# Rebalancing the residual adds between Vector and GpSimd, reordering the opening loads and projections, and moving the first half-row write-back earlier

A Trainium2 kernel in raw Bass, reviewed for correctness before it was run.

## The reference

~~~python
import numpy as np
import jax
import jax.numpy as jnp
def _softmax(x, axis=-1):
    return jax.nn.softmax(x, axis=axis)
def _gelu(x):
    return jax.nn.gelu(x, approximate=True)
def _silu(x):
    return jax.nn.silu(x)
def _sigmoid(x):
    return jax.nn.sigmoid(x)
def _layernorm(x, axis=-1, eps=1e-05):
    m = jnp.mean(x, axis=axis, keepdims=True)
    v = jnp.var(x, axis=axis, keepdims=True)
    return (x - m) / jnp.sqrt(v + eps)
def _scatter_add(tgt, idx, src, axis=0):
    return tgt.at[idx].add(src)
def _segment_sum(src, seg, n):
    return jax.ops.segment_sum(src, seg, n)
kernel_name = 'mk_xattn_seq_d1_seqx_r2_4e2fd5'
def setup_inputs(seed: int=0):
    np.random.seed(seed)
    _w = jnp.asarray
    def _rec_inputs():
        import jax
        import jax.numpy as jnp
        _rk = jax.random.key(seed)
        x = 7.22e-05 + 1 * jax.random.normal(jax.random.fold_in(_rk, 1), (32, 512, 512), jnp.float32)
        _lenS = 512 - jax.random.randint(jax.random.fold_in(_rk, 7), (32,), 0, max(1, 512 // 4) + 1, jnp.int32)
        _lenS2 = 512 - jax.random.randint(jax.random.fold_in(_rk, 8), (32,), 0, max(1, 512 // 4) + 1, jnp.int32)
        _ctx_1024P = jax.random.normal(jax.random.fold_in(_rk, 11), (32, 16, 512), jnp.float32)
        _ctx_1024c = jax.random.dirichlet(jax.random.fold_in(_rk, 511), 0.3 * jnp.ones((16,), jnp.float32), (32, 512))
        _ctx_1024t = jnp.einsum('bsk,bkd->bsd', _ctx_1024c, _ctx_1024P)
        _ctx_1024t = _ctx_1024t * jax.lax.rsqrt(jnp.mean(jnp.square(_ctx_1024t)) + 1e-12) * 0.953939
        ctx_1024 = 4.13588e-05 + 0.999923 * (_ctx_1024t + 0.3 * jax.random.normal(jax.random.fold_in(_rk, 611), (32, 512, 512), jnp.float32))
        return (x, ctx_1024)
    x, ctx_1024 = _rec_inputs()
    def _L0_xattn_setup():
        import jax, jax.numpy as jnp
        import numpy as np
        NH = 16
        key = jax.random.key(seed)
        ks = jax.random.split(key, 5)
        B, N, D = (4, 1024, 512)
        return {'tgt': jax.random.normal(ks[0], (B, N, D), dtype=jnp.float32), 'memory': jax.random.normal(ks[1], (B, N, D), dtype=jnp.float32), 'Wq': jax.random.normal(ks[2], (D, D), dtype=jnp.float32) * (1.0 / np.sqrt(D)), 'Wk': jax.random.normal(ks[3], (D, D), dtype=jnp.float32) * (1.0 / np.sqrt(D)), 'Wv': jax.random.normal(ks[4], (D, D), dtype=jnp.float32) * (1.0 / np.sqrt(D))}
    _L0_xattn_all = _L0_xattn_setup()
    _L0_xattn_in = {k: v for k, v in _L0_xattn_all.items() if k in ('Wq', 'Wk', 'Wv')}
    del _L0_xattn_all
    return {'x': x, 'ctx_1024': ctx_1024, 'L0_xattn_Wq': _L0_xattn_in['Wq'], 'L0_xattn_Wk': _L0_xattn_in['Wk'], 'L0_xattn_Wv': _L0_xattn_in['Wv']}
def reference(x, ctx_1024, L0_xattn_Wq, L0_xattn_Wk, L0_xattn_Wv):
    import jax
    import jax.numpy as jnp
    def _L0_xattn_ref(tgt, memory, Wq, Wk, Wv):
        import jax, jax.numpy as jnp
        import numpy as np
        NH = 16
        B, N, D = tgt.shape
        dk = D // NH
        scale = 1.0 / np.sqrt(dk)
        q = (tgt @ Wq.T).reshape(B, N, NH, dk).transpose(0, 2, 1, 3)
        k = (memory @ Wk.T).reshape(B, N, NH, dk).transpose(0, 2, 1, 3)
        v = (memory @ Wv.T).reshape(B, N, NH, dk).transpose(0, 2, 1, 3)
        scores = jnp.einsum('bhqd,bhkd->bhqk', q, k) * scale
        probs = jax.nn.softmax(scores, axis=-1)
        att = jnp.einsum('bhqk,bhkd->bhqd', probs, v)
        att = att.transpose(0, 2, 1, 3).reshape(B, N, D)
        tgt2 = att[0]
        return tgt + tgt2
    x = _L0_xattn_ref(x, ctx_1024, L0_xattn_Wq, L0_xattn_Wk, L0_xattn_Wv)
    return x
_drawn_inputs = setup_inputs
def setup_inputs(seed=0):
    import zlib
    import numpy as np
    out = dict(_drawn_inputs(seed))
    spreads = {}
    factors = {}
    for name, (base, spread) in spreads.items():
        noise = np.random.default_rng([zlib.crc32(name.encode()), seed]).standard_normal(out[name].shape)
        drawn = base * np.exp(spread * noise) if base else spread * noise
        out[name] = jnp.asarray(drawn.astype(out[name].dtype))
    for name, factor in factors.items():
        out[name] = (out[name] * factor).astype(out[name].dtype)
    return out
~~~

## The kernel before

This version passed the check below.

~~~python
from contextlib import ExitStack
import concourse.bass as bass
from concourse import mybir
F32 = mybir.dt.float32
F32R = mybir.dt.float32r
ALU = mybir.AluOpType
ACT = mybir.ActivationFunctionType
AX_X = mybir.AxisListType.X
P = 128
HEADS = 16
DK = 32
HPG = P // DK
BPG = 4
def cross_attention_add(nc, x, ctx, wq, wk, wv, out):
    B, N, D = x.shape
    T = N // P
    C = D // P
    HG = HEADS // HPG
    G = B // BPG
    RING = G - 1
    HALF = D // 2
    HALF_HEADS, HALF_GROUPS = HEADS // 2, HG // 2
    AHEAD = 3
    MAX_AHEAD = 2
    S_BANKS = AHEAD + 1
    FIRST_BACK = 1
    PT_SLOTS = HPG + 2
    Q_SLOTS = 2 * HPG
    WARM_UP = 8
    SCALE = float(DK) ** -0.5
    HI, LO = 0, 1
    PASSES = ((HI, HI), (HI, LO), (LO, HI))
    DVE_GROUPS = (0, 2, 4, 6)
    POOL_GROUPS = (1, 3, 5, 7)
    assert T == 4 and C == 4 and HG == 4 and N == 512 and D == HEADS * DK
    x_rows = x.rearrange("b (j p) d -> p j b d", p=P)
    out_rows = out.rearrange("b (j p) d -> p j b d", p=P)
    with ExitStack() as stack:
        def sb(name, shape, dtype=F32, where=stack):
            return where.enter_context(nc.sbuf_tensor(name, shape, dtype))
        def sem(name):
            return stack.enter_context(nc.semaphore(name))
        x_first = sb("x_first", [P, T, BPG, D])
        CTX_RAW, WV_RAW, X0_T, WK_T, W_T, CTX_T = RING - 3, RING - 2, RING - 1, RING + 1, RING + 3, RING + 5
        with ExitStack() as early:
            sb("x_slots", [P, X0_T, BPG, D], where=early)
            x0_t = sb("x0_t", [P, 2, C, N], F32R, where=early)
            wk_t = sb("wk_t", [P, 2, C, D], F32R, where=early)
            w_t = sb("w_t", [P, 2, C, D], F32R, where=early)
            ctx_t = sb("ctx_t", [P, 2, C, N], F32R, where=early)
            wq_raw = sb("wq_raw", [P, C, D], where=early)
            wk_raw = sb("wk_raw", [P, C, D], where=early)
        ring = sb("ring", [P, 2 * RING, BPG, D])
        probs = sb("probs", [P, 2, N])
        probs_t = sb("probs_t", [P, PT_SLOTS, T, P])
        ctx_raw, wv_raw = ring[:, CTX_RAW, :, :], ring[:, WV_RAW, :, :]
        ident = sb("ident", [P, P])
        q_t = sb("q_t", [P, HG, N])
        q_diag = sb("q_diag", [P, 2, Q_SLOTS, P], F32R)
        k_t = sb("k_t", [P, 2, HG, N], F32R)
        v = sb("v", [P, T, D])
        att_t = sb("att_t", [P, HG, P])
        att = sb("att", [P, D])
        neg_max = sb("neg_max", [P, HEADS])
        row_sum = sb("row_sum", [P, HEADS])
        recip = sb("recip", [P, HEADS])
        bank = stack.enter_context(nc.psum_tensor("bank", [P, 8, 512], F32))
        PT_BANK, ATT_T_BANK, ATT_BANK = S_BANKS, S_BANKS + 2, S_BANKS + 3
        att_t_ps = bank[:, ATT_T_BANK, :].rearrange("p (g n) -> p g n", g=HG)
        att_ps = bank[:, ATT_BANK, :]
        ctx_loaded, wk_loaded, x0_loaded, wq_loaded, wv_loaded = (
            sem(n) for n in ("ctx_loaded", "wk_loaded", "x0_left_loaded", "wq_first_loaded", "wv_loaded"))
        wq_rest_loaded, x0_right_loaded = sem("wq_rest_loaded"), sem("x0_right_loaded")
        first_loaded, first_rest_loaded = sem("first_loaded"), sem("first_rest_loaded")
        loaded = [None] + [sem(f"loaded{g}") for g in range(1, G)]
        added = [sem(f"added{g}") for g in range(G)]
        stored = [sem(f"stored{g}") for g in range(G)]
        ident_ready, q_zeroed = sem("ident_ready"), sem("q_zeroed")
        bank_filled, dve_evacuated, act_evacuated = sem("bank_filled"), sem("dve_evacuated"), sem("act_evacuated")
        q_hi_ready, q_lo_ready = sem("q_hi_ready"), sem("q_lo_ready")
        scores_ready, max_ready, exp_ready = sem("scores_ready"), sem("max_ready"), sem("exp_ready")
        transposed, probs_t_ready = sem("transposed"), sem("probs_t_ready")
        att_t_summed, att_t_ready = sem("att_t_summed"), sem("att_t_ready")
        att_back, recip_ready, att_ready, att_ps_ready = (
            sem("att_back"), sem("recip_ready"), sem("att_ready"), sem("att_ps_ready"))
        STEPS = (["warm up", "wq_t", "warm up", "x0_t", "x0_t", "x0_t", "x0_t", "queries", "wq_t", "wq_t", "queries", "wq_t"]
                 + ["wk_t", "wk_t", "queries", "wk_t", "wk_t", "ctx_t", "queries", "ctx_t", "ctx_t", "ctx_t"]
                 + ["keys", "wv_t", "wv_t", "keys", "wv_t", "wv_t", "keys", "lay out queries", "keys"]
                 + ["values", "values", "first scores", "values", "values"])
        VALUES_BANK = S_BANKS
        EVACUATION = {"queries": "act", "values": "dve"}
        jobs, job_bank, jobs_of, steps = [], [], {}, []
        for what in STEPS:
            if what in ("warm up", "lay out queries", "first scores"):
                steps.append(what)
            else:
                i = len(jobs_of.setdefault(what, []))
                jobs_of[what].append(len(jobs))
                steps.append(len(jobs))
                job_bank.append(VALUES_BANK + i if what == "values" else len(jobs) % 8)
                jobs.append((what, i, EVACUATION.get(what, "split")))
        last_job = {what: numbers[-1] + 1 for what, numbers in jobs_of.items()}
        OPERANDS = {"queries": ("x0_t", "wq_t"), "keys": ("ctx_t", "wk_t"), "values": ("ctx_t", "wv_t")}
        by_act = [how in ("split", "act") for *_, how in jobs]
        by_dve = [how in ("split", "dve") for *_, how in jobs]
        def emptied(eng, n):
            eng.wait_ge(act_evacuated, sum(by_act[:n]))
            eng.wait_ge(dve_evacuated, sum(by_dve[:n]))
        def job_dest(n):
            kind, i, how = jobs[n]
            if how == "split":
                to = {"wq_t": w_t, "x0_t": x0_t, "wk_t": wk_t, "ctx_t": ctx_t, "wv_t": w_t, "keys": k_t}[kind]
                if kind in ("wq_t", "wk_t"):
                    return to[:, HI, :, i * P:(i + 1) * P], to[:, LO, :, i * P:(i + 1) * P]
                return to[:, HI, i, :], to[:, LO, i, :]
            return q_t[:, i, :] if kind == "queries" else v[:, i, :]
        def as_dest(ps, dest):
            return ps.rearrange("p (c n) -> p c n", n=P) if len(dest.shape) == 3 else ps
        def unit(j, half=1):
            return j + half
        def unit_cols(j, half):
            return slice(half * HALF, (half + 1) * HALF) if isinstance(j, int) and j == 0 else slice(0, D)
        def x_slot(j, g, cols=slice(0, D)):
            if g == 0:
                return x_first[:, j, :, cols]
            return ring[:, (j % 2) * RING + (g - 1), :, cols]
        def laid_out_at(more):
            return [h for h in range(HPG // 2, HEADS, HPG) if h + Q_SLOTS < HEADS or more]
        block = stack.enter_context(nc.Block())
        @block.sync
        def _(sp):
            def load(j, g):
                sp.dma_start(x_slot(j, g), x_rows[:, j, g * BPG:(g + 1) * BPG, :]).then_inc(loaded[g], 16)
            def store(j, g, half=1):
                sp.wait_ge(added[g], unit(j, half) + 1)
                cols = unit_cols(j, half)
                sp.dma_start(out_rows[:, j, g * BPG:(g + 1) * BPG, cols], x_slot(j, g, cols)).then_inc(stored[g], 16)
            def reload(j, g):
                sp.wait_ge(stored[g], (unit(j) + 1) * 16)
                sp.wait_ge(loaded[g], (j + 2) * 16)
                load(j + 2, g)
            sp.dma_start(wq_raw[:, 0, :], wq[0:P, :]).then_inc(wq_loaded, 16)
            for cols, loads in ((slice(0, HALF), x0_loaded), (slice(HALF, D), x0_right_loaded)):
                sp.dma_start(x_first[:, :, 0, cols], x_rows[:, :, 0, cols]).then_inc(loads, 16)
            sp.dma_start(wq_raw[:, 1:, :], wq[P:, :].rearrange("(t p) d -> p t d", p=P)).then_inc(wq_rest_loaded, 16)
            for rows, to, loads in ((wk, wk_raw, wk_loaded), (ctx[0], ctx_raw, ctx_loaded), (wv, wv_raw, wv_loaded)):
                sp.dma_start(to[:, :, :], rows.rearrange("(t p) d -> p t d", p=P)).then_inc(loads, 16)
            held_until = {CTX_RAW: last_job["ctx_t"], WV_RAW: last_job["wv_t"], X0_T: last_job["queries"],
                          X0_T + 1: last_job["queries"], WK_T: last_job["keys"], WK_T + 1: last_job["keys"]}
            sp.dma_start(x_first[:, 0, 1:BPG, :], x_rows[:, 0, 1:BPG, :]).then_inc(first_loaded, 16)
            for g in range(1, CTX_RAW + 1):
                load(0, g)
            for j in range(1, T):
                sp.dma_start(x_first[:, j, 1:BPG, :], x_rows[:, j, 1:BPG, :]).then_inc(first_rest_loaded, 16)
            for g in range(CTX_RAW + 1, G):
                sp.wait_ge(bank_filled, held_until[g - 1])
                load(0, g)
            for g in range(1, G):
                sp.wait_ge(bank_filled, held_until.get(RING + g - 1, len(jobs)))
                sp.wait_ge(loaded[g], 16)
                load(1, g)
            for g in range(G):
                store(0, g, 0)
            LAG = 2
            for j in range(2):
                for g in range(G):
                    store(j, g)
                    if g - LAG >= 1:
                        reload(j, g - LAG)
                for g in range(G - LAG, G):
                    reload(j, g)
            with sp.Fori(2, T) as j:
                for g in range(G):
                    store(j, g)
            for g in range(G):
                sp.wait_ge(stored[g], (unit(T - 1) + 1) * 16)
        @block.gpsimd
        def _(pool):
            nc.gpsimd.memset(ident[:, :], 0.0).then_inc(ident_ready, 1)
            pool.wait_ge(ident_ready, 1)
            nc.gpsimd.affine_select(out=ident[:, :], in_=ident[:, :], compare_op=ALU.not_equal, fill=1.0, base=0,
                                    pattern=[[-1, P]], channel_multiplier=1).then_inc(ident_ready, 1)
            nc.gpsimd.memset(q_diag[:, :, :, :].bitcast(F32), 0.0).then_inc(q_zeroed, 1)
            def add_unit(j, half=1):
                cols = unit_cols(j, half)
                pool.wait_ge(att_ready, unit(j, half) + 1)
                for g in POOL_GROUPS:
                    pool.wait_ge(loaded[g], (j + 1) * 16)
                    xs = x_slot(j, g, cols)
                    a = att[:, cols]
                    nc.gpsimd.tensor_tensor(xs, xs, a.unsqueeze(1).to_broadcast([P, BPG, a.shape[1]]),
                                            ALU.add).then_inc(added[g], 1)
            add_unit(0, 0)
            add_unit(0, 1)
            with pool.Fori(1, T) as j:
                add_unit(j)
        @block.tensor
        def _(pe):
            mm = nc.tensor.matmul
            inputs = {("wq_t", 0): wq_loaded, ("wq_t", 1): wq_rest_loaded, ("x0_t", 0): x0_loaded,
                      ("x0_t", C // 2): x0_right_loaded, ("wk_t", 0): wk_loaded, ("ctx_t", 0): ctx_loaded,
                      ("wv_t", 0): wv_loaded}
            raws = {"wq_t": wq_raw, "x0_t": x_first[:, :, 0, :], "wk_t": wk_raw, "ctx_t": ctx_raw, "wv_t": wv_raw}
            def project(n):
                kind, i, _ = jobs[n]
                ps = bank[:, job_bank[n], :]
                if (kind, i) in inputs:
                    pe.wait_ge(inputs[kind, i], 16)
                users = [m + 1 for m in range(n) if job_bank[m] == job_bank[n]]
                if users:
                    emptied(pe, users[-1])
                if kind in raws:
                    for m in range(T):
                        t, c = (i, m) if kind in ("wq_t", "wk_t") else (m, i)
                        last = nc.tensor.transpose(ps[:, m * P:(m + 1) * P], raws[kind][:, t, c * P:(c + 1) * P], ident[:, :])
                else:
                    chunk = slice(i * P, (i + 1) * P)
                    for c in range(C):
                        a_job, b_job = (jobs_of[operand] for operand in OPERANDS[kind])
                        b_job = b_job[c if kind == "values" else i]
                        if i == 0 or c == 0:
                            emptied(pe, max(a_job[c], b_job) + 1)
                        for a, b in PASSES:
                            left, right = {"queries": (w_t[:, a, c, chunk], x0_t[:, b, c, :]),
                                           "keys": (wk_t[:, a, c, chunk], ctx_t[:, b, c, :]),
                                           "values": (ctx_t[:, a, c, chunk], w_t[:, b, c, :])}[kind]
                            last = mm(ps, left, right,
                                      start=(c == 0 and (a, b) == PASSES[0]), stop=(c == C - 1 and (a, b) == PASSES[-1]))
                last.then_inc(bank_filled, 1)
            def scores(j, h):
                g = h // HPG
                if h % HPG == 0:
                    pe.wait_ge(q_lo_ready, j * HG + g + 1)
                for a, b in PASSES:
                    last = mm(bank[:, h % S_BANKS, :], q_diag[:, a, h % Q_SLOTS, :], k_t[:, b, g, :],
                              start=((a, b) == PASSES[0]), stop=((a, b) == PASSES[-1]))
                last.then_inc(scores_ready, 1)
            def weigh_values(j, g):
                pe.wait_ge(probs_t_ready, j * HEADS + (g + 1) * HPG)
                if isinstance(j, int) and j == 0 and g == 0:
                    emptied(pe, len(jobs))
                else:
                    pe.wait_ge(att_t_ready, j * HG + g)
                for t in range(T):
                    for i in range(HPG):
                        h = g * HPG + i
                        last = mm(att_t_ps[i * DK:(i + 1) * DK, g, :], v[:, t, h * DK:(h + 1) * DK],
                                  probs_t[:, h % PT_SLOTS, t, :], start=(t == 0), stop=(t == T - 1),
                                  tile_position=(0, i * DK))
                last.then_inc(att_t_summed, 1)
            def turn_back(j, groups, half=1):
                pe.wait_ge(att_t_ready, j * HG + groups.stop)
                if not (isinstance(j, int) and unit(j, half) == 0):
                    pe.wait_ge(added[DVE_GROUPS[-1]], unit(j, half))
                for g in groups:
                    last = nc.tensor.transpose(att_ps[:, g * P:(g + 1) * P], att_t[:, g, :], ident[:, :])
                last.then_inc(att_back, 1)
            def heads(j, more):
                for h in range(HEADS):
                    pe.wait_ge(exp_ready, j * HEADS + h + 1)
                    for t in range(T):
                        last = nc.tensor.transpose(bank[:, PT_BANK + h % 2, t * P:(t + 1) * P],
                                                   probs[:, h % 2, t * P:(t + 1) * P], ident[:, :])
                    last.then_inc(transposed, 1)
                    if h + AHEAD < HEADS:
                        scores(j, h + AHEAD)
                    elif more:
                        scores(j + 1, h + AHEAD - HEADS)
                    if h % HPG == 0 and h > 0:
                        weigh_values(j, h // HPG - 1)
                    if isinstance(j, int) and j == 0 and h == HALF_HEADS + FIRST_BACK:
                        turn_back(0, range(0, HALF_GROUPS), 0)
                weigh_values(j, HG - 1)
            pe.wait_ge(ident_ready, 2)
            for what in steps:
                if what == "warm up":
                    for _ in range(WARM_UP):
                        nc.tensor.transpose(bank[:, 7, 0:P], ident[:, :], ident[:, :])
                elif what == "first scores":
                    emptied(pe, last_job["keys"])
                    for h in range(AHEAD):
                        scores(0, h)
                elif isinstance(what, int):
                    project(what)
            emptied(pe, jobs_of["values"][1] + 1)
            heads(0, True)
            turn_back(0, range(HALF_GROUPS, HG))
            with pe.Fori(1, T - 1) as j:
                heads(j, True)
                turn_back(j, range(HG))
            heads(T - 1, False)
            turn_back(T - 1, range(HG))
        @block.scalar
        def _(act):
            def empty(n):
                if by_act[n]:
                    act.wait_ge(bank_filled, n + 1)
                    ps = bank[:, job_bank[n], :]
                    if jobs[n][0] == "queries":
                        nc.scalar.mul(job_dest(n), ps, SCALE).then_inc(act_evacuated, 1)
                    else:
                        high, _ = job_dest(n)
                        nc.scalar.copy(high, as_dest(ps, high)).then_inc(act_evacuated, 1)
            def query_high(j, g):
                for i in range(HPG):
                    rows = slice(i * DK, (i + 1) * DK)
                    last = nc.scalar.copy(q_diag[rows, HI, (g * HPG + i) % Q_SLOTS, :], q_t[rows, g, bass.ds(j * P, P)])
                last.then_inc(q_hi_ready, 1)
            def copy_transposed(j, h):
                act.wait_ge(transposed, j * HEADS + h + 1)
                nc.scalar.copy(probs_t[:, h % PT_SLOTS, :, :],
                               bank[:, PT_BANK + h % 2, :].rearrange("p (t n) -> p t n", t=T)).then_inc(probs_t_ready, 1)
            def heads(j, more):
                for h in range(HEADS):
                    act.wait_ge(max_ready, j * HEADS + h + 1)
                    nc.scalar.activation(probs[:, h % 2, :], bank[:, h % S_BANKS, :], ACT.Exp, bias=neg_max[:, h:h + 1],
                                         scale=1.0, accum_out=row_sum[:, h:h + 1]).then_inc(exp_ready, 1)
                    if h > 0:
                        copy_transposed(j, h - 1)
                    if h in laid_out_at(more):
                        g = (h + Q_SLOTS) // HPG
                        act.wait_ge(scores_ready, j * HEADS + (g - 1) * HPG)
                        query_high(j + g // HG, g % HG)
                copy_transposed(j, HEADS - 1)
            for what in steps:
                if what == "lay out queries":
                    act.wait_ge(q_zeroed, 1)
                    act.wait_ge(act_evacuated, sum(by_act[:last_job["queries"]]))
                    for g in range(Q_SLOTS // HPG):
                        query_high(0, g)
                elif isinstance(what, int):
                    empty(what)
            with act.Fori(0, T - 1) as j:
                heads(j, True)
            heads(T - 1, False)
        @block.vector
        def _(dve):
            def empty(n):
                if by_dve[n]:
                    ps = bank[:, job_bank[n], :]
                    if jobs[n][-1] == "split":
                        high, low = job_dest(n)
                        dve.wait_ge(act_evacuated, sum(by_act[:n + 1]))
                        nc.vector.tensor_tensor(low, as_dest(ps, low), high.bitcast(F32),
                                                ALU.subtract).then_inc(dve_evacuated, 1)
                    else:
                        dve.wait_ge(bank_filled, n + 1)
                        nc.vector.tensor_copy(job_dest(n), ps).then_inc(dve_evacuated, 1)
            def query_low(j, g):
                dve.wait_ge(q_hi_ready, j * HG + g + 1)
                for i in range(HPG):
                    rows, slot = slice(i * DK, (i + 1) * DK), (g * HPG + i) % Q_SLOTS
                    last = nc.vector.tensor_tensor(q_diag[rows, LO, slot, :], q_t[rows, g, bass.ds(j * P, P)],
                                                   q_diag[rows, HI, slot, :].bitcast(F32), ALU.subtract)
                last.then_inc(q_lo_ready, 1)
            def head_max(j, h):
                dve.wait_ge(scores_ready, j * HEADS + h + 1)
                nc.vector.tensor_reduce(neg_max[:, h:h + 1], bank[:, h % S_BANKS, :], AX_X, ALU.max,
                                        negate=True).then_inc(max_ready, 1)
            def invert_sums(j, g):
                dve.wait_ge(exp_ready, j * HEADS + (g + 1) * HPG)
                cols = slice(g * HPG, (g + 1) * HPG)
                nc.vector.reciprocal(recip[:, cols], row_sum[:, cols]).then_inc(recip_ready, 1)
            def copy_att_t(j, g):
                dve.wait_ge(att_t_summed, j * HG + g + 1)
                nc.vector.tensor_copy(att_t[:, g, :], att_t_ps[:, g, :]).then_inc(att_t_ready, 1)
            def normalize(j, half=1):
                cols = unit_cols(j, half)
                hs = slice(cols.start // DK, cols.stop // DK)
                dve.wait_ge(att_back, unit(j, half) + 1)
                dve.wait_ge(recip_ready, j * HG + hs.stop // HPG)
                if unit(j, half) > 0:
                    dve.wait_ge(added[POOL_GROUPS[-1]], unit(j, half))
                back = att_ps[:, cols].rearrange("p (h d) -> p h d", d=DK)
                inverse = recip[:, hs].unsqueeze(2).to_broadcast([P, hs.stop - hs.start, DK])
                nc.vector.tensor_tensor(att[:, cols].rearrange("p (h d) -> p h d", d=DK), back, inverse,
                                        ALU.mult).then_inc(att_ready, 1)
                nc.vector.tensor_tensor(back, back, inverse, ALU.mult).then_inc(att_ps_ready, 1)
            def add(j, g, half=1):
                cols = unit_cols(j, half)
                dve.wait_ge(att_ps_ready, unit(j, half) + 1)
                if g == 0:
                    if isinstance(j, int) and j == 0:
                        dve.wait_ge(first_loaded, 16)
                    else:
                        dve.wait_ge(first_rest_loaded, (T - 1) * 16)
                else:
                    dve.wait_ge(loaded[g], (j + 1) * 16)
                xs = x_slot(j, g, cols)
                a = att_ps[:, cols]
                nc.vector.tensor_tensor(xs, xs, a.unsqueeze(1).to_broadcast([P, BPG, a.shape[1]]),
                                        ALU.add).then_inc(added[g], 1)
            def heads(j, more, adds):
                adds = list(adds)
                for h in range(MAX_AHEAD, HEADS):
                    head_max(j, h)
                    if h % HPG == 2 and h > HPG:
                        invert_sums(j, h // HPG - 1)
                    if (h - AHEAD) % HPG == 0 and h > AHEAD:
                        copy_att_t(j, (h - AHEAD) // HPG - 1)
                    if h - AHEAD in laid_out_at(more):
                        g = (h - AHEAD + Q_SLOTS) // HPG
                        query_low(j + g // HG, g % HG)
                    if j == 0 and h == HALF_HEADS + FIRST_BACK + AHEAD:
                        normalize(0, 0)
                        adds = [(0, g, 0) for g in DVE_GROUPS]
                    if adds and (h % 3 == 0 or j == 0):
                        add(*adds.pop(0))
                while adds:
                    add(*adds.pop(0))
                invert_sums(j, HG - 1)
                if more:
                    for h in range(MAX_AHEAD):
                        head_max(j + 1, h)
                    query_low(j + 1, HALF_GROUPS - 1)
                copy_att_t(j, HG - 1)
            for what in steps:
                if what == "lay out queries":
                    for g in range(Q_SLOTS // HPG):
                        query_low(0, g)
                elif what == "first scores":
                    for h in range(MAX_AHEAD):
                        head_max(0, h)
                elif isinstance(what, int):
                    empty(what)
            heads(0, True, [])
            normalize(0)
            for j in range(1, T):
                heads(j, j + 1 < T, [(j - 1, g) for g in DVE_GROUPS])
                normalize(j)
            for g in DVE_GROUPS:
                add(T - 1, g)
_INS = ["x", "ctx_1024", "L0_xattn_Wq", "L0_xattn_Wk", "L0_xattn_Wv"]
def kernel(**inputs):
    import numpy as _np
    import concourse.bacc as _bacc
    from concourse import mybir as _mybir
    from concourse.bass_utils import run_bass_kernel_spmd as _run
    nc = _bacc.Bacc("TRN2", target_bir_lowering=False, num_devices=1)
    arrays, args = {}, []
    for name in _INS:
        a = _np.ascontiguousarray(inputs[name])
        arrays[f"in_{name}_dram"] = a
        args.append(nc.dram_tensor(f"in_{name}_dram", a.shape, _mybir.dt.from_np(a.dtype), kind="ExternalInput").ap())
    shape = arrays["in_x_dram"].shape
    out = nc.dram_tensor("out_0_dram", shape, _mybir.dt.float32, kind="ExternalOutput").ap()
    cross_attention_add(nc, *args, out)
    r = _run(nc, [arrays], core_ids=[0])
    return r.results[0]["out_0_dram"]
~~~

## The change

The change shifts one residual-add group from the Vector engine to GpSimd, because Vector sits on the softmax path. It loads two row blocks of `wq` in the first transfer, so that two weight transposes run before `x0` arrives. The first half of the attention output is turned back earlier and normalized one head earlier, and Vector's adds are spread over the even heads. The second half-unit no longer waits for GpSimd to finish the first, since the two halves use different columns of `att`.

~~~diff
--- before.py
+++ after.py
@@ -29,10 +29,10 @@
     WARM_UP = 8
     SCALE = float(DK) ** -0.5
     HI, LO = 0, 1
     PASSES = ((HI, HI), (HI, LO), (LO, HI))
-    DVE_GROUPS = (0, 2, 4, 6)
-    POOL_GROUPS = (1, 3, 5, 7)
+    DVE_GROUPS = (0, 2, 4)
+    POOL_GROUPS = (1, 3, 5, 6, 7)
     assert T == 4 and C == 4 and HG == 4 and N == 512 and D == HEADS * DK
     x_rows = x.rearrange("b (j p) d -> p j b d", p=P)
     out_rows = out.rearrange("b (j p) d -> p j b d", p=P)
     with ExitStack() as stack:
@@ -82,9 +82,9 @@
         transposed, probs_t_ready = sem("transposed"), sem("probs_t_ready")
         att_t_summed, att_t_ready = sem("att_t_summed"), sem("att_t_ready")
         att_back, recip_ready, att_ready, att_ps_ready = (
             sem("att_back"), sem("recip_ready"), sem("att_ready"), sem("att_ps_ready"))
-        STEPS = (["warm up", "wq_t", "warm up", "x0_t", "x0_t", "x0_t", "x0_t", "queries", "wq_t", "wq_t", "queries", "wq_t"]
+        STEPS = (["warm up", "wq_t", "wq_t", "warm up", "x0_t", "x0_t", "x0_t", "x0_t", "queries", "wq_t", "queries", "wq_t"]
                  + ["wk_t", "wk_t", "queries", "wk_t", "wk_t", "ctx_t", "queries", "ctx_t", "ctx_t", "ctx_t"]
                  + ["keys", "wv_t", "wv_t", "keys", "wv_t", "wv_t", "keys", "lay out queries", "keys"]
                  + ["values", "values", "first scores", "values", "values"])
         VALUES_BANK = S_BANKS
@@ -138,12 +138,13 @@
             def reload(j, g):
                 sp.wait_ge(stored[g], (unit(j) + 1) * 16)
                 sp.wait_ge(loaded[g], (j + 2) * 16)
                 load(j + 2, g)
-            sp.dma_start(wq_raw[:, 0, :], wq[0:P, :]).then_inc(wq_loaded, 16)
+            wq_rows = wq.rearrange("(t p) d -> p t d", p=P)
+            sp.dma_start(wq_raw[:, 0:2, :], wq_rows[:, 0:2, :]).then_inc(wq_loaded, 16)
             for cols, loads in ((slice(0, HALF), x0_loaded), (slice(HALF, D), x0_right_loaded)):
                 sp.dma_start(x_first[:, :, 0, cols], x_rows[:, :, 0, cols]).then_inc(loads, 16)
-            sp.dma_start(wq_raw[:, 1:, :], wq[P:, :].rearrange("(t p) d -> p t d", p=P)).then_inc(wq_rest_loaded, 16)
+            sp.dma_start(wq_raw[:, 2:, :], wq_rows[:, 2:, :]).then_inc(wq_rest_loaded, 16)
             for rows, to, loads in ((wk, wk_raw, wk_loaded), (ctx[0], ctx_raw, ctx_loaded), (wv, wv_raw, wv_loaded)):
                 sp.dma_start(to[:, :, :], rows.rearrange("(t p) d -> p t d", p=P)).then_inc(loads, 16)
             held_until = {CTX_RAW: last_job["ctx_t"], WV_RAW: last_job["wv_t"], X0_T: last_job["queries"],
                           X0_T + 1: last_job["queries"], WK_T: last_job["keys"], WK_T + 1: last_job["keys"]}
@@ -196,9 +197,9 @@
                 add_unit(j)
         @block.tensor
         def _(pe):
             mm = nc.tensor.matmul
-            inputs = {("wq_t", 0): wq_loaded, ("wq_t", 1): wq_rest_loaded, ("x0_t", 0): x0_loaded,
+            inputs = {("wq_t", 0): wq_loaded, ("wq_t", 2): wq_rest_loaded, ("x0_t", 0): x0_loaded,
                       ("x0_t", C // 2): x0_right_loaded, ("wk_t", 0): wk_loaded, ("ctx_t", 0): ctx_loaded,
                       ("wv_t", 0): wv_loaded}
             raws = {"wq_t": wq_raw, "x0_t": x_first[:, :, 0, :], "wk_t": wk_raw, "ctx_t": ctx_raw, "wv_t": wv_raw}
             def project(n):
@@ -261,16 +262,16 @@
                     for t in range(T):
                         last = nc.tensor.transpose(bank[:, PT_BANK + h % 2, t * P:(t + 1) * P],
                                                    probs[:, h % 2, t * P:(t + 1) * P], ident[:, :])
                     last.then_inc(transposed, 1)
+                    if isinstance(j, int) and j == 0 and h == HALF_HEADS + FIRST_BACK:
+                        turn_back(0, range(0, HALF_GROUPS), 0)
                     if h + AHEAD < HEADS:
                         scores(j, h + AHEAD)
                     elif more:
                         scores(j + 1, h + AHEAD - HEADS)
                     if h % HPG == 0 and h > 0:
                         weigh_values(j, h // HPG - 1)
-                    if isinstance(j, int) and j == 0 and h == HALF_HEADS + FIRST_BACK:
-                        turn_back(0, range(0, HALF_GROUPS), 0)
                 weigh_values(j, HG - 1)
             pe.wait_ge(ident_ready, 2)
             for what in steps:
                 if what == "warm up":
@@ -368,9 +369,9 @@
                 cols = unit_cols(j, half)
                 hs = slice(cols.start // DK, cols.stop // DK)
                 dve.wait_ge(att_back, unit(j, half) + 1)
                 dve.wait_ge(recip_ready, j * HG + hs.stop // HPG)
-                if unit(j, half) > 0:
+                if j > 0:
                     dve.wait_ge(added[POOL_GROUPS[-1]], unit(j, half))
                 back = att_ps[:, cols].rearrange("p (h d) -> p h d", d=DK)
                 inverse = recip[:, hs].unsqueeze(2).to_broadcast([P, hs.stop - hs.start, DK])
                 nc.vector.tensor_tensor(att[:, cols].rearrange("p (h d) -> p h d", d=DK), back, inverse,
@@ -392,21 +393,21 @@
                                         ALU.add).then_inc(added[g], 1)
             def heads(j, more, adds):
                 adds = list(adds)
                 for h in range(MAX_AHEAD, HEADS):
+                    if adds and h % 2 == 0:
+                        add(*adds.pop(0))
                     head_max(j, h)
                     if h % HPG == 2 and h > HPG:
                         invert_sums(j, h // HPG - 1)
                     if (h - AHEAD) % HPG == 0 and h > AHEAD:
                         copy_att_t(j, (h - AHEAD) // HPG - 1)
                     if h - AHEAD in laid_out_at(more):
                         g = (h - AHEAD + Q_SLOTS) // HPG
                         query_low(j + g // HG, g % HG)
-                    if j == 0 and h == HALF_HEADS + FIRST_BACK + AHEAD:
+                    if j == 0 and h == HALF_HEADS + FIRST_BACK + AHEAD - 1:
                         normalize(0, 0)
                         adds = [(0, g, 0) for g in DVE_GROUPS]
-                    if adds and (h % 3 == 0 or j == 0):
-                        add(*adds.pop(0))
                 while adds:
                     add(*adds.pop(0))
                 invert_sums(j, HG - 1)
                 if more:
~~~

## The check

The check is the build for the chip, then a run in the instruction-level simulator with its race detector on. The run must end, and the outputs must be finite and agree with the reference within bounds. The ways it can end:

A. it passes
B. a data race: two accesses to the same memory (SBUF, PSUM or DRAM) that nothing orders, a PSUM bank conflict among them
C. a semaphore race: a wait that different increments can meet, or an increment or clear that is not ordered with a wait and can change what the wait sees
D. deadlock or hang: instructions wait on each other for ever, whether the build finds the cycle, the simulator stops, or the run times out
E. NaN or inf turns up in an output or on the way
F. wrong values: finite, but they differ from the reference by more than the check allows
G. a read of memory that was never written or still holds another tile's data, or an access out of bounds
H. the build refuses the kernel: no space, an operand or instruction that the hardware rules do not allow, or a check of the builder such as low-precision accumulation
I. the chip stops the program with an error

## The review, before the run

**The dropped wait in `normalize` (most suspect).** `if j > 0:` removes the wait on `added[7]` for unit 1 (j=0, half=1).
- GpSimd may still be reading `att` for unit 0 at that point. `unit_cols(0, 0)` is columns 0:256 and `unit_cols(0, 1)` is 256:512, so Vector writes bytes that GpSimd is not reading.
- The first full-width write is `normalize(1)`. It waits `added[7] >= 2`, which covers units 0 and 1. Group 7 is still last in `POOL_GROUPS`, so group 6's read comes before that increment.
- `att_ready` may now reach 2 before GpSimd tests for 1. Only Vector increments it, in order, so `wait_ge` remains correct.
- Vector touches no x slot of groups 1, 3, 5, 6 or 7, so nothing else relied on that wait.

**PSUM bank 7 (`att_ps`).** PE writes it; Vector reads it and rescales it in place.
- `turn_back` waits on `added[DVE_GROUPS[-1]]`, now `added[4]`. Adds pop in the order 0, 2, 4, so group 4 is the last reader.
- The second half needs `added[4] >= 1`; j=1 needs 2, and so on. No PE write overlaps a Vector read.
- No accumulation group is open in that bank when the transposes move ahead of `scores(0, 12)`.

**Deadlock from the earlier turn-back.**
- At PE h=9, `turn_back` waits `att_t_ready >= 2`, which is Vector's `copy_att_t(0, 1)` at h=11.
- That step needs `scores(0, 11)` and `weigh_values(0, 1)`, both issued at PE h=8.
- `weigh_values(0, 1)` needs `probs_t_ready >= 8`, supplied by ScalarE at h=8, and `att_t_ready >= 1`, supplied by Vector at h=7.
- Vector's `normalize(0, 0)` also sits at h=11, after that copy. It needs `att_back >= 1` and `recip_ready >= 2`; the second reciprocal runs at h=10.
- `head_max(0, 12)` follows, and PE issues `scores(0, 12)` straight after the turn-back. No cycle.

**Adds in Vector's `heads`.**
- For j=0 they run at h=12, at h=14 and in the trailing `while`, before `copy_att_t(0, 3)`, which the second turn-back needs.
- For j≥1 they run at h=2, 4 and 6. The preceding `normalize` has raised `att_ps_ready`.
- The `loaded[g] >= 48` wait in `heads(3)` depends on reloads gated by `added >= 2`, all reachable earlier.

**Group 6 on GpSimd.**
- `added[6]` has a single incrementing engine and receives five increments. The stores wait for 1 through 5, and the final wait is `stored >= 80` from five stores.
- GpSimd waits `loaded[6]` itself. Slots 5 and 12 (formerly `wv_raw` and part of `ctx_t`) are released by `bank_filled` before the load, as for groups 5 and 7.

**Opening order.**
- Counts per kind are still four. Jobs 0 and 1 are `wq_t`, 2–5 are `x0_t`, 6 is query 0 and 7 is `wq_t` 2; from job 8 on the numbering is unchanged.
- `wq_t` 1 reads `wq_raw[:, 1]`, now covered by `wq_loaded`. `("wq_t", 2)` waits for the rest.
- Query 0 waits evacuation of jobs 0–5. Query 1 inherits that, and its `wq_t` is job 1. Queries 2 and 3 wait through jobs 7 and 9.
- Warm-up transposes use bank 7 before job 7, on PE only.
- `held_until` values (17, 20, 26, 28) are the same as before.

**Shapes.** `wq_rows[:, 0:2, :]` and `[:, 2:, :]` match `wq_raw` slices of [128, 2, 512].

**Aliasing.** `wq_raw` and `wk_raw` overlay `probs` and `probs_t`. Their last reads (jobs 9 and 14) still long precede the first exponential.

**Numerics.** The operations and their precision are unchanged. Each x element still gets exactly one add.

The least trusted place is the unordered access to the two halves of `att`, safe only because columns 0:256 and 256:512 are disjoint. A checker fine enough for the half-row stores, which already overlapped adds on the other columns, should separate them.

Chances: A 92%, B 3%, C 1%, D 2%, E 0.3%, F 0.7%, G 0.4%, H 0.4%, I 0.2%.

Forecast: A.

## The result

The version passed the check.

## An earlier try

An earlier version of this change failed with a semaphore race:

~~~text
SemaphoreRace: DVE (I-1986) increments semaphore 122:added6 from 1 to 2 and is not ordered after SP (I-107)'s wait for it >= 1, which can be met by Pool (I-329) (incremented it to 1) and also by this update: on hardware the wait may pass after either.
~~~

From that version to this one:

~~~diff
--- before.py
+++ after.py
@@ -30,10 +30,8 @@
     SCALE = float(DK) ** -0.5
     HI, LO = 0, 1
     PASSES = ((HI, HI), (HI, LO), (LO, HI))
-    DVE_GROUPS = (0, 2, 4, 6)
-    POOL_GROUPS = (1, 3, 5, 7)
-    FIRST_DVE_GROUPS = (0, 2, 4)
-    FIRST_POOL_GROUPS = (1, 3, 5, 6, 7)
+    DVE_GROUPS = (0, 2, 4)
+    POOL_GROUPS = (1, 3, 5, 6, 7)
     assert T == 4 and C == 4 and HG == 4 and N == 512 and D == HEADS * DK
     x_rows = x.rearrange("b (j p) d -> p j b d", p=P)
     out_rows = out.rearrange("b (j p) d -> p j b d", p=P)
@@ -187,7 +185,7 @@
             def add_unit(j, half=1):
                 cols = unit_cols(j, half)
                 pool.wait_ge(att_ready, unit(j, half) + 1)
-                for g in POOL_GROUPS if half else FIRST_POOL_GROUPS:
+                for g in POOL_GROUPS:
                     pool.wait_ge(loaded[g], (j + 1) * 16)
                     xs = x_slot(j, g, cols)
                     a = att[:, cols]
@@ -254,8 +252,7 @@
             def turn_back(j, groups, half=1):
                 pe.wait_ge(att_t_ready, j * HG + groups.stop)
                 if not (isinstance(j, int) and unit(j, half) == 0):
-                    last_group = FIRST_DVE_GROUPS[-1] if isinstance(j, int) and j == 0 else DVE_GROUPS[-1]
-                    pe.wait_ge(added[last_group], unit(j, half))
+                    pe.wait_ge(added[DVE_GROUPS[-1]], unit(j, half))
                 for g in groups:
                     last = nc.tensor.transpose(att_ps[:, g * P:(g + 1) * P], att_t[:, g, :], ident[:, :])
                 last.then_inc(att_back, 1)
@@ -409,7 +406,7 @@
                         query_low(j + g // HG, g % HG)
                     if j == 0 and h == HALF_HEADS + FIRST_BACK + AHEAD - 1:
                         normalize(0, 0)
-                        adds = [(0, g, 0) for g in FIRST_DVE_GROUPS]
+                        adds = [(0, g, 0) for g in DVE_GROUPS]
                 while adds:
                     add(*adds.pop(0))
                 invert_sums(j, HG - 1)
~~~

## Which parts matter

Each of these was run through the same check:

- the change without its part at lines 33 to 34 (from `DVE_GROUPS = (0, 2, 4, 6)`) of the kernel before: passed the check
- the change without its part at lines 86 to 145 (from `STEPS = (["warm up", "wq_t", "warm up", "x0_t", "x0_t", "x0_t", "x0_t"`) of the kernel before: failed with a data race ("RaceCondition: Single-core race (core 0) / READ(wq_raw) without proper synchronization with prior op WRITE(wq_raw) that updates wq_rest_loaded to 16, but this READ only waited on wq_rest_loaded >= 0. The prior op is SDMA packets on HWDGE queue of SP (qSPDynamicHW) engines 0,1,2,3,4,5,6,7,8,9,10,11,12,13,14,15 (#3 on engine 0). / Prior Instruction I-55 :  SP DMACopy out=[dt.float32@wq_raw_set+512:[[2048, 128], [512, 3], [1, 512]]] in=[dt.float32@in_L0_xattn_Wq_dram_set+65536:[[512, 128], [65536, 3], [1, 512]]] queue=qSPDynamicHW mode=Copy oob_is_err=True ")
- the change without its part at lines 200 to 200 (from `inputs = {("wq_t", 0): wq_loaded, ("wq_t", 1): wq_rest_loaded, ("x0_t"`) of the kernel before: passed the check

## Why

**One incrementing engine per `added[g]`.** The earlier try decides this place. There GpSimd added group 6 for the first half-unit only (`FIRST_POOL_GROUPS`), and Vector did so afterwards. So `added6` went to 1 by Pool and to 2 by DVE, and the tool stopped with a `SemaphoreRace` against SP's wait for `>= 1`.

That wait is `sp.wait_ge(added[g], unit(j, half) + 1)` with unit 0, which guards the store of columns 0:256. If Vector's increment had come first, SP could have stored those columns before GpSimd added to them. That consequence is read from the code.

This version gives group 6 to GpSimd in every unit. GpSimd's five increments follow one another in its own program order, so the value 1 can only mean that unit 0 is done. The run without lines 33 to 34 also passed: groups 0, 2, 4, 6 stayed with Vector throughout, again one engine per semaphore. Unless something orders the two engines, what matters is a fixed owner, not which one.

**The narrowed wait `if j > 0:`.** For unit 1, Vector now writes `att[:, 256:512]` while GpSimd may still read `att[:, 0:256]`. The columns are disjoint by `unit_cols`. The next full-width write, in `normalize(1)`, waits for `added[7] >= 2`. Group 7 is last in `POOL_GROUPS`, so every GpSimd read of units 0 and 1 comes first. The wait is written `added[POOL_GROUPS[-1]]`, so it would follow the tuple if another group came last.

**The split load of `wq`.** The key of the wait must not come after the first block that its load brings. The first transfer now brings blocks 0 and 1, and `("wq_t", 2): wq_rest_loaded` guards the rest.
- With the old load and steps but the new key, the run failed. The tool reports a read of `wq_raw` that "only waited on wq_rest_loaded >= 0", against a transfer of three blocks. Block 1 was in that transfer, and `wq_t` 1 no longer waited for it.
- With the new load and the old key, the run passed. `wq_t` 1 then waits for more than it needs, and the later transposes follow it on PE.

**The earlier turn-back.** PE reaches `turn_back` at h=9 and waits for `att_t_ready >= 2`. The second increment is Vector's `copy_att_t(0, 1)` at h=11. It needs `scores(0, 11)` and `weigh_values(0, 1)`, both of which PE issues at h=8. At Vector's h=11, `copy_att_t` stands above `normalize(0, 0)`.

Two small slips would hang (neither run):
- With `FIRST_BACK` at 0, the new position puts the turn-back of h=8 ahead of `weigh_values(0, 1)`. PE would wait on its own later instruction.
- With `normalize(0, 0)` at h=10, Vector would wait for `att_back` before making the copy that PE's turn-back needs.

**Bank 7.** The second turn-back waits for `added[DVE_GROUPS[-1]]`, now `added[4]`. The adds pop in the order 0, 2, 4, so Vector's last read of the bank comes before PE writes it. The turn-back's other wait, `att_t_ready >= 4`, is met by `copy_att_t(0, 3)`, which also stands after those adds in Vector's program.

**Not settled.** No run left out `if j > 0:`, the turn-back's move or the new spacing of the adds. For these the evidence is the pass of the whole and the trace through the code. Nor does any run show whether the earlier try would have passed with the old wait kept.

## On a chip

Nothing shown ran on a chip, so whether the new split saves time is open; the Trainium skill's "GPSIMD Engine Reference" measures a two-input add there at about twice Vector's time. Its page "PSUM — Partial Sum Buffer" says that engines meeting in one bank and quadrant collide even at disjoint columns, so on silicon bank 7 rests on the `att_back`, `att_t_ready` and `added[4]` waits, which the code has.

## The review in hindsight

The forecast was right. The deciding step was "`added[6]` has a single incrementing engine and receives five increments", together with "Vector touches no x slot of groups 1, 3, 5, 6 or 7, so nothing else relied on that wait". The earlier try broke both statements, and it failed there.

The review also matched the `wq` load to its wait: "`wq_t` 1 reads `wq_raw[:, 1]`, now covered by `wq_loaded`". The run that kept the old load and steps beside the new key failed at that coupling.

One real weakness is the ranking. It put the least trust in the two halves of `att`; the 1% for C was no error, since the check found no such race in this version. The place where a neighbouring version did fail is the ownership of `added[g]`, and the line that states it stands far down the list.

## What to carry to other kernels

When work moves from one engine to another, check that every semaphore counting it keeps one incrementing engine over all trips. A hand-over part-way lets an early wait be met by the wrong increment unless something orders the two engines. When a load is split differently, move the wait's key with it: here a key that was too early passed and waited for more than it needed, while one that was too late was a data race. Check also that a load waited for early does not itself wait on the engine that waits for it.
